# Filler matmuls on the tensor engine during the last combine batch and before the second expert block

A Trainium2 kernel in raw Bass, reviewed for correctness before it was run.

## The reference

~~~python
import numpy as np
import jax
import jax.numpy as jnp
def _softmax(x, axis=-1):
    return jax.nn.softmax(x, axis=axis)
def _gelu(x):
    return jax.nn.gelu(x, approximate=True)
def _silu(x):
    return jax.nn.silu(x)
def _sigmoid(x):
    return jax.nn.sigmoid(x)
def _layernorm(x, axis=-1, eps=1e-05):
    m = jnp.mean(x, axis=axis, keepdims=True)
    v = jnp.var(x, axis=axis, keepdims=True)
    return (x - m) / jnp.sqrt(v + eps)
def _scatter_add(tgt, idx, src, axis=0):
    return tgt.at[idx].add(src)
def _segment_sum(src, seg, n):
    return jax.ops.segment_sum(src, seg, n)
kernel_name = 'mk_xattn_ffn_d2_seqx_r4_0dec0f'
def setup_inputs(seed: int=0):
    np.random.seed(seed)
    _w = jnp.asarray
    def _rec_inputs():
        import jax
        import jax.numpy as jnp
        _rk = jax.random.key(seed)
        x = 7.22e-05 + 1 * jax.random.normal(jax.random.fold_in(_rk, 1), (4, 512, 512), jnp.float32)
        _lenS = 512 - jax.random.randint(jax.random.fold_in(_rk, 7), (4,), 0, max(1, 512 // 4) + 1, jnp.int32)
        _lenS2 = 512 - jax.random.randint(jax.random.fold_in(_rk, 8), (4,), 0, max(1, 512 // 4) + 1, jnp.int32)
        _ctx_1024P = jax.random.normal(jax.random.fold_in(_rk, 11), (4, 16, 256), jnp.float32)
        _ctx_1024c = jax.random.dirichlet(jax.random.fold_in(_rk, 511), 0.3 * jnp.ones((16,), jnp.float32), (4, 512))
        _ctx_1024t = jnp.einsum('bsk,bkd->bsd', _ctx_1024c, _ctx_1024P)
        _ctx_1024t = _ctx_1024t * jax.lax.rsqrt(jnp.mean(jnp.square(_ctx_1024t)) + 1e-12) * 0.953939
        ctx_1024 = 2.81802e-05 + 1.00001 * (_ctx_1024t + 0.3 * jax.random.normal(jax.random.fold_in(_rk, 611), (4, 512, 256), jnp.float32))
        return (x, ctx_1024)
    x, ctx_1024 = _rec_inputs()
    def _L0_xattn_setup():
        import jax, jax.numpy as jnp
        import numpy as np
        key = jax.random.key(seed)
        ks = jax.random.split(key, 6)
        B, L, N, C, D = (8, 128, 512, 256, 128)
        return {'teacher_logits': jax.random.normal(ks[0], (B, L, N), dtype=jnp.float32), 'teacher_features': jax.random.normal(ks[1], (B, N, C), dtype=jnp.float32), 'Wq': jax.random.normal(ks[2], (D, C), dtype=jnp.float32) * (1.0 / np.sqrt(C)), 'bq': jnp.zeros((D,), dtype=jnp.float32), 'Wk': jax.random.normal(ks[3], (D, C), dtype=jnp.float32) * (1.0 / np.sqrt(C)), 'bk': jnp.zeros((D,), dtype=jnp.float32)}
    _L0_xattn_all = _L0_xattn_setup()
    _L0_xattn_in = {k: v for k, v in _L0_xattn_all.items() if k in ('Wq', 'bq', 'Wk', 'bk')}
    del _L0_xattn_all
    def _L0_ffn_setup():
        import jax, jax.numpy as jnp
        import numpy as np
        B, T, D, F, E, K = (2, 256, 512, 192, 16, 2)
        key = jax.random.key(seed)
        k0, k1, k2, k3, k4 = jax.random.split(key, 5)
        scale = 0.02
        return {'x': jax.random.normal(k0, (B, T, D), dtype=jnp.float32), 'router_w': jax.random.normal(k1, (D, E), dtype=jnp.float32) * scale, 'gate_w': jax.random.normal(k2, (E, D, F), dtype=jnp.float32) * scale, 'up_w': jax.random.normal(k3, (E, D, F), dtype=jnp.float32) * scale, 'down_w': jax.random.normal(k4, (E, F, D), dtype=jnp.float32) * scale}
    _L0_ffn_all = _L0_ffn_setup()
    _L0_ffn_in = {k: v for k, v in _L0_ffn_all.items() if k in ('router_w', 'gate_w', 'up_w', 'down_w')}
    del _L0_ffn_all
    def _L1_xattn_setup():
        import jax, jax.numpy as jnp
        import numpy as np
        B_, L_, D_MODEL = (4, 512, 256)
        D_STATE, D_CONV, EXPAND = (16, 4, 2)
        D_INNER = EXPAND * D_MODEL
        DT_RANK = (D_MODEL + 15) // 16
        def silu(x):
            return x * jax.nn.sigmoid(x)
        key = jax.random.key(seed)
        ks = jax.random.split(key, 10)
        f32 = jnp.float32
        hidden_states = jax.random.normal(ks[0], (B_, L_, D_MODEL), dtype=f32)
        z = jax.random.normal(ks[1], (B_, D_INNER, L_), dtype=f32)
        in_proj_w = jax.random.normal(ks[2], (D_INNER, D_MODEL), dtype=f32) * 0.02
        conv_w = jax.random.normal(ks[3], (D_INNER, 1, D_CONV), dtype=f32) * 0.1
        conv_b = jax.random.normal(ks[4], (D_INNER,), dtype=f32) * 0.02
        x_proj_w = jax.random.normal(ks[5], (DT_RANK + 2 * D_STATE, D_INNER), dtype=f32) * 0.02
        dt_proj_w = jax.random.uniform(ks[6], (D_INNER, DT_RANK), dtype=f32, minval=-DT_RANK ** (-0.5), maxval=DT_RANK ** (-0.5))
        dt = jnp.exp(jax.random.uniform(ks[7], (D_INNER,), dtype=f32, minval=np.log(0.001), maxval=np.log(0.1)))
        dt_proj_b = jnp.log(jnp.expm1(dt))
        A_log = jnp.log(jnp.broadcast_to(jnp.arange(1, D_STATE + 1, dtype=f32), (D_INNER, D_STATE)))
        D = jnp.ones((D_INNER,), f32)
        return {'hidden_states': hidden_states, 'z': z, 'in_proj_w': in_proj_w, 'conv_w': conv_w, 'conv_b': conv_b, 'x_proj_w': x_proj_w, 'dt_proj_w': dt_proj_w, 'dt_proj_b': dt_proj_b, 'A_log': A_log, 'D': D}
    _L1_xattn_all = _L1_xattn_setup()
    _L1_xattn_in = {k: v for k, v in _L1_xattn_all.items() if k in ('in_proj_w', 'conv_w', 'conv_b', 'x_proj_w', 'dt_proj_w', 'dt_proj_b', 'A_log', 'D')}
    del _L1_xattn_all
    def _L1_ffn_setup():
        import jax, jax.numpy as jnp
        import numpy as np
        B, S, D = (2, 1024, 512)
        E, DFF = (8, 2048)
        TOP_K = 2
        key = jax.random.key(seed)
        ks = jax.random.split(key, 4)
        scale_in = 1.0 / np.sqrt(D)
        scale_ff = 1.0 / np.sqrt(DFF)
        return {'hidden_states': jax.random.normal(ks[0], (B, S, D), dtype=jnp.float32), 'gate_w': jax.random.normal(ks[1], (E, D), dtype=jnp.float32) * scale_in, 'w1': jax.random.normal(ks[2], (E, D, DFF), dtype=jnp.float32) * scale_in, 'b1': jnp.zeros((E, DFF), dtype=jnp.float32), 'w2': jax.random.normal(ks[3], (E, DFF, D), dtype=jnp.float32) * scale_ff, 'b2': jnp.zeros((E, D), dtype=jnp.float32)}
    _L1_ffn_all = _L1_ffn_setup()
    _L1_ffn_in = {k: v for k, v in _L1_ffn_all.items() if k in ('gate_w', 'w1', 'b1', 'w2', 'b2')}
    del _L1_ffn_all
    return {'x': x, 'ctx_1024': ctx_1024, 'L0_xattn_Wq': _L0_xattn_in['Wq'], 'L0_xattn_bq': _L0_xattn_in['bq'], 'L0_xattn_Wk': _L0_xattn_in['Wk'], 'L0_xattn_bk': _L0_xattn_in['bk'], 'L0_ffn_router_w': _L0_ffn_in['router_w'], 'L0_ffn_gate_w': _L0_ffn_in['gate_w'], 'L0_ffn_up_w': _L0_ffn_in['up_w'], 'L0_ffn_down_w': _L0_ffn_in['down_w'], 'L1_xattn_in_proj_w': _L1_xattn_in['in_proj_w'], 'L1_xattn_conv_w': _L1_xattn_in['conv_w'], 'L1_xattn_conv_b': _L1_xattn_in['conv_b'], 'L1_xattn_x_proj_w': _L1_xattn_in['x_proj_w'], 'L1_xattn_dt_proj_w': _L1_xattn_in['dt_proj_w'], 'L1_xattn_dt_proj_b': _L1_xattn_in['dt_proj_b'], 'L1_xattn_A_log': _L1_xattn_in['A_log'], 'L1_xattn_D': _L1_xattn_in['D'], 'L1_ffn_gate_w': _L1_ffn_in['gate_w'], 'L1_ffn_w1': _L1_ffn_in['w1'], 'L1_ffn_b1': _L1_ffn_in['b1'], 'L1_ffn_w2': _L1_ffn_in['w2'], 'L1_ffn_b2': _L1_ffn_in['b2']}
def reference(x, ctx_1024, L0_xattn_Wq, L0_xattn_bq, L0_xattn_Wk, L0_xattn_bk, L0_ffn_router_w, L0_ffn_gate_w, L0_ffn_up_w, L0_ffn_down_w, L1_xattn_in_proj_w, L1_xattn_conv_w, L1_xattn_conv_b, L1_xattn_x_proj_w, L1_xattn_dt_proj_w, L1_xattn_dt_proj_b, L1_xattn_A_log, L1_xattn_D, L1_ffn_gate_w, L1_ffn_w1, L1_ffn_b1, L1_ffn_w2, L1_ffn_b2):
    import jax
    import jax.numpy as jnp
    def _L0_xattn_ref(teacher_logits, teacher_features, Wq, bq, Wk, bk):
        import jax, jax.numpy as jnp
        import numpy as np
        query = jnp.einsum('bnc,dc->bnd', teacher_features, Wq) + bq
        key = jnp.einsum('bnc,dc->bnd', teacher_features, Wk) + bk
        energy = jnp.einsum('bnd,bmd->bnm', query, key)
        attention = jax.nn.softmax(energy, axis=-1)
        x_m = jnp.einsum('bln,bmn->blm', teacher_logits, attention)
        return x_m
    def _L0_ffn_ref(x, router_w, gate_w, up_w, down_w):
        import jax, jax.numpy as jnp
        import numpy as np
        B, T, D, F, E, K = (2, 256, 512, 192, 16, 2)
        scores = jnp.einsum('btd,de->bte', x, router_w).astype(jnp.float32)
        probs = jax.nn.softmax(scores, axis=-1)
        routing_weights, routing_idx = jax.lax.top_k(probs, K)
        routing_weights = routing_weights / jnp.sum(routing_weights, axis=-1, keepdims=True)
        routing_weights = routing_weights.astype(x.dtype)
        one_hot = jax.nn.one_hot(routing_idx, E, dtype=x.dtype)
        combine = jnp.einsum('btk,btke->bte', routing_weights, one_hot)
        g = jnp.einsum('btd,edf->ebtf', x, gate_w)
        u = jnp.einsum('btd,edf->ebtf', x, up_w)
        h = jax.nn.silu(g) * u
        expert_out = jnp.einsum('ebtf,efd->ebtd', h, down_w)
        out = jnp.einsum('ebtd,bte->btd', expert_out, combine)
        return out
    def _L1_xattn_ref(hidden_states, z, in_proj_w, conv_w, conv_b, x_proj_w, dt_proj_w, dt_proj_b, A_log, D):
        import jax, jax.numpy as jnp
        import numpy as np
        B_, L_, D_MODEL = (4, 512, 256)
        D_STATE, D_CONV, EXPAND = (16, 4, 2)
        D_INNER = EXPAND * D_MODEL
        DT_RANK = (D_MODEL + 15) // 16
        def silu(x):
            return x * jax.nn.sigmoid(x)
        Bsz, L, _ = hidden_states.shape
        d_inner, _, d_conv = conv_w.shape
        dt_rank = dt_proj_w.shape[1]
        d_state = A_log.shape[1]
        x = jnp.einsum('bld,ed->bel', hidden_states, in_proj_w)
        xc = jax.lax.conv_general_dilated(x, conv_w, window_strides=(1,), padding=[(d_conv - 1, 0)], feature_group_count=d_inner, dimension_numbers=('NCH', 'OIH', 'NCH'))
        x = silu(xc + conv_b[None, :, None])
        x_dbl = jnp.einsum('bdl,ed->bel', x, x_proj_w)
        dt_low, Bm, Cm = jnp.split(x_dbl, [dt_rank, dt_rank + d_state], axis=1)
        dt = jnp.einsum('brl,dr->bdl', dt_low, dt_proj_w)
        dt = jax.nn.softplus(dt + dt_proj_b[None, :, None])
        A = -jnp.exp(A_log)
        dt_t = jnp.moveaxis(dt, -1, 0)
        B_t = jnp.moveaxis(Bm, -1, 0)
        C_t = jnp.moveaxis(Cm, -1, 0)
        u_t = jnp.moveaxis(x, -1, 0)
        def step(state, inp):
            d, b, c, u = inp
            dA = jnp.exp(d[..., None] * A)
            state = state * dA + (d * u)[..., None] * b[:, None, :]
            y = jnp.einsum('bdn,bn->bd', state, c)
            return (state, y)
        state0 = jnp.zeros((Bsz, d_inner, d_state), x.dtype)
        _, ys = jax.lax.scan(step, state0, (dt_t, B_t, C_t, u_t))
        y = jnp.moveaxis(ys, 0, 2)
        y = y + D[None, :, None] * x
        y = y * silu(z)
        return jnp.swapaxes(y, 1, 2)
    def _L1_ffn_ref(hidden_states, gate_w, w1, b1, w2, b2):
        import jax, jax.numpy as jnp
        import numpy as np
        B, S, D = (2, 1024, 512)
        E, DFF = (8, 2048)
        TOP_K = 2
        b, s, d = hidden_states.shape
        x = hidden_states.reshape(-1, d)
        router_logits = x @ gate_w.T
        _, sel = jax.lax.top_k(router_logits.sum(axis=0), TOP_K)
        rw = jax.nn.softmax(router_logits[:, sel].astype(jnp.float32), axis=1)
        rw = rw.astype(x.dtype)
        w1s, b1s = (w1[sel], b1[sel])
        w2s, b2s = (w2[sel], b2[sel])
        h = jax.nn.gelu(jnp.einsum('nd,kdf->knf', x, w1s) + b1s[:, None, :])
        y = jnp.einsum('knf,kfd->knd', h, w2s) + b2s[:, None, :]
        out = jnp.einsum('nk,knd->nd', rw, y)
        return out.reshape(b, s, -1)
    x = x + _L0_xattn_ref(_layernorm(x, axis=-1), ctx_1024, L0_xattn_Wq, L0_xattn_bq, L0_xattn_Wk, L0_xattn_bk)
    x = x + _L0_ffn_ref(_layernorm(x, axis=-1), L0_ffn_router_w, L0_ffn_gate_w, L0_ffn_up_w, L0_ffn_down_w)
    x = x + _L1_xattn_ref(ctx_1024, _layernorm(x, axis=-1), L1_xattn_in_proj_w, L1_xattn_conv_w, L1_xattn_conv_b, L1_xattn_x_proj_w, L1_xattn_dt_proj_w, L1_xattn_dt_proj_b, L1_xattn_A_log, L1_xattn_D)
    x = x + _L1_ffn_ref(_layernorm(x, axis=-1), L1_ffn_gate_w, L1_ffn_w1, L1_ffn_b1, L1_ffn_w2, L1_ffn_b2)
    return x
_drawn_inputs = setup_inputs
def setup_inputs(seed=0):
    import zlib
    import numpy as np
    out = dict(_drawn_inputs(seed))
    spreads = {'L0_xattn_bq': (0.0, 0.1),
     'L0_xattn_bk': (0.0, 2.0),
     'L1_xattn_D': (1.0, 0.6),
     'L1_ffn_b1': (0.0, 0.408),
     'L1_ffn_b2': (0.0, 0.279)}
    factors = {'L0_ffn_router_w': 3.497,
     'L0_ffn_gate_w': 3.325,
     'L0_ffn_up_w': 3.277,
     'L0_ffn_down_w': 3.269,
     'L1_xattn_in_proj_w': 3.667,
     'L1_xattn_conv_w': 3.742,
     'L1_xattn_conv_b': 8.0,
     'L1_xattn_x_proj_w': 8.0,
     'L1_xattn_dt_proj_w': 8.0,
     'L1_xattn_dt_proj_b': 8.0,
     'L1_xattn_A_log': 8.0}
    for name, (base, spread) in spreads.items():
        noise = np.random.default_rng([zlib.crc32(name.encode()), seed]).standard_normal(out[name].shape)
        drawn = base * np.exp(spread * noise) if base else spread * noise
        out[name] = jnp.asarray(drawn.astype(out[name].dtype))
    for name, factor in factors.items():
        out[name] = (out[name] * factor).astype(out[name].dtype)
    return out
~~~

## The kernel before

This version passed the check below.

Parts that the change does not touch are left out, as marked.

~~~python
from contextlib import ExitStack, contextmanager
import concourse.bass as bass
from concourse import mybir
ALU = mybir.AluOpType
ACT = mybir.ActivationFunctionType
AX = mybir.AxisListType.X
F32 = mybir.dt.float32
F32R = mybir.dt.float32r
I32 = mybir.dt.int32
U32 = mybir.dt.uint32
ds = bass.ds
P = 128
EPS = 1e-5
TOP = 2
DMA = 16
PAIR = 2
WQ = 4
class Steps:
    def __init__(self, eng, sem):
        self.eng, self.sem, self.n, self.base = eng, sem, 0, 0
    def mark(self, ins):
        ins.then_inc(self.sem, 1)
        self.n += 1
    def wait(self, apart=None):
        if apart:
            apart(self.eng, self.sem, self.base + self.n)
        else:
            self.eng.wait_ge(self.sem, self.base + self.n)
    @contextmanager
# ... lines 30 to 36 left out
def build_program(nc, x, ctx, Wq, bq, Wk, bk, router_w, gate_w, up_w, down_w, in_w, conv_w, conv_b,
                  xp_w, dtp_w, dtp_b, A_log, D_skip, gate2_w, w1, b1, w2, b2, out):
    B, L, DM = x.shape
    C = ctx.shape[2]
    CK = C // P
    T = L // P
    NT = B * T
    K = DM // P
    E, _, F = gate_w.shape
    FH = F // 2
    NS = A_log.shape[1]
    DI = in_w.shape[0]
    DC = DI // P
    R = dtp_w.shape[1]
    TAPS = conv_w.shape[2]
    XD = R + 2 * NS
    E2, _, FF = w1.shape
    FT = FF // P
    SLOT_TILES = B * L * TOP // P + E
    SLOTS = SLOT_TILES * P
    NP = NS // PAIR
    UB = DC * NP
    HP = NP // 2
    GB = 2 * DC
# ... lines 61 to 64 left out
    def dram(name, shape):
        return nc.dram_tensor(name, shape, F32, kind="Internal").ap()
# ... lines 67 to 74 left out
    with top:
        def sem(name):
            return top.enter_context(nc.semaphore(name))
        def sb(stack, name, shape, dt=F32):
            return stack.enter_context(nc.sbuf_tensor(name, shape, dt))
        DA = [top.enter_context(nc.psum_tensor(f"decay{i}", [P, PAIR, L], F32)) for i in range(2)]
        PS = [DA[i // 2][:, i % 2, :] for i in range(4)]
        PS += [top.enter_context(nc.psum_tensor(f"bank{i}", [P, 512], F32))[:] for i in range(4, 8)]
        YS, TURN, UP, DOWN = PS[4:8]
        ident = sb(top, "ident", [P, P])
        ones = sb(top, "ones", [P, P])
        gate2T = sb(top, "gate2T", [P, K, E2])
        minus_half = sb(top, "minus_half", [P, T])
        stats = sb(top, "stats", [P, T, 6])
# ... lines 89 to 96 left out
        zero = sb(top, "zero", [P, PAIR, 1])
        logits = sb(top, "logits", [P, NT, E2])
        rwf = sb(top, "rwf", [P, TOP, NT])
        lidx = sb(top, "lidx", [P, 8], U32)
        a = ExitStack()
        DT = sb(a, "DT", [P, B, DC, L])
        DTU = sb(a, "DTU", [P, B, DC, L])
        U = sb(a, "U", [P, DC, L])
# ... lines 105 to 111 left out
        SC = sb(a, "SC", [P, NT, E])
# ... lines 113 to 118 left out
        XP = sb(s, "XP", [P, DC, L + TAPS - 1])
        XH = sb(s, "XH", [P, DC, L])
        ZZ = sb(s, "ZZ", [P, DC, L])
        ND = sb(s, "ND", [P, DC, L])
        RL = sb(s, "RL", [P, DC, L])
# ... lines 124 to 133 left out
        nat_dtp = sb(w, "nat_dtp", [P, DC, R])
        nat_g2 = sb(w, "nat_g2", [E2, DM])
        nat_A = sb(w, "nat_A", [P, DC, NS])
        nat_ctx = sb(w, "nat_ctx", [P, NT, C])
        w.close()
        q = ExitStack()
        QKT = sb(q, "QKT", [P, 2, L])
        XNT = sb(q, "XNT", [P, K, L])
        ATT = sb(q, "ATT", [P, K, L])
        PR = sb(q, "PR", [P, T, L])
        X1A = sb(q, "X1A", [P, T, DM])
        XN1 = sb(q, "XN1", [P, T, DM])
        XN = sb(q, "XN", [P, T, DM])
        XB = sb(q, "XB", [P, T, DM])
# ... lines 148 to 154 left out
        S = [sb(m, f"S{j}", [P, PAIR, L]) for j in range(NP)]
# ... lines 156 to 161 left out
        IF = sb(r, "IF", [P, TOP, NT])
        OH = sb(r, "OH", [P, TOP, NT, E])
        MM = sb(r, "MM", [P, NT, E])
        PX = sb(r, "PX", [P, NT + 1, E])
        PO = sb(r, "PO", [P, NT, E])
        PSEL = sb(r, "PSEL", [P, TOP, NT, E])
# ... lines 168 to 189 left out
        WGU = [sb(f, f"WGU{i}", [P, 2, K, F]) for i in range(2)]
        WD = [sb(f, f"WD{i}", [FH, 2, DM]) for i in range(2)]
        XG = [sb(f, f"XG{i}", [P, DM]) for i in range(2)]
        XGT = [sb(f, f"XGT{i}", [P, K, P]) for i in range(2)]
        gcol = [sb(f, f"gcol{i}", [P, 1], I32) for i in range(2)]
        TG = [sb(f, f"TG{i}", [P, F]) for i in range(2)]
        HH = [sb(f, f"HH{i}", [P, F]) for i in range(2)]
        HT = [sb(f, f"HT{i}", [FH, 2, P]) for i in range(2)]
        YT = sb(f, "YT", [P, DM])
# ... lines 199 to 206 left out
        ZT = sb(g, "ZT", [P, T, DM])
# ... lines 208 to 212 left out
        shift3 = sb(g, "shift3", [P, T])
        tsum = sb(g, "tsum", [P, E2])
        lsum = sb(g, "lsum", [P, E2])
        lmax = sb(g, "lmax", [P, 8])
        lidf = sb(g, "lidf", [P, TOP])
        lsel = sb(g, "lsel", [P, TOP, NT])
        loh = sb(g, "loh", [P, TOP, E2])
        ltmp = sb(g, "ltmp", [P, TOP, NT, E2])
        lme = sb(g, "lme", [P, NT])
        lden = sb(g, "lden", [P, NT])
# ... lines 223 to 231 left out
        HF = [sb(h, f"HF{i}", [P, L]) for i in range(2)]
        HFH = [sb(h, f"HFH{i}", [P, L], F32R) for i in range(2)]
        HFL = [sb(h, f"HFL{i}", [P, L], F32R) for i in range(2)]
        O = sb(h, "O", [P, T, DM])
# ... lines 236 to 238 left out
        XS = sb(h, "XS", [P, K // 2, L])
        XSH = [sb(h, f"XSH{i}", [P, K, L], F32R) for i in range(2)]
        XSL = [sb(h, f"XSL{i}", [P, K, L], F32R) for i in range(2)]
# ... lines 242 to 381 left out
        setup = [
# ... lines 383 to 388 left out
            ([nat_dtp[:, c, :] for c in range(DC)], P, R, dtpT[:]),
            ([nat_g2[:, k * P:(k + 1) * P] for k in range(K)], E2, P, gate2T[:].rearrange("p k e -> p (k e)")),
        ]
        NAT_LOADS, SMALL_LOADS = 3, 11
        AHEAD = 6
        ALL = B * UB
        cuts = [AHEAD + (ALL - AHEAD) * j // SLOT_TILES for j in range(SLOT_TILES + 1)]
        def units(j):
            return list(range(HP, AHEAD)) if j < 0 else list(range(cuts[j], cuts[j + 1])) if j < SLOT_TILES else []
        def split(j):
            us = units(j)
            ends = [i + 1 for i, u in enumerate(us) if u % HP == HP - 1 and i + 1 < len(us)]
            at = ends[0] if ends else (len(us) + 1) // 2
            return us[:at], us[at:], bool(ends)
        def bu(u):
# ... lines 404 to 406 left out
        def _(sp):
# ... lines 408 to 441 left out
            with sp.Fori(0, B - 1) as b:
                sequence_transfers(b, False)
            sequence_transfers(B - 1, True)
            def last_use(j):
                return j // HP * (UB // 2) + (DC - 1) * HP + j % HP + 1
# ... lines 447 to 483 left out
            def rows_of(j):
                lo, hi = (cuts[j - 1] if j else 0), cuts[j]
                for b in range(1, B):
                    for p in range(NP):
# ... lines 488 to 528 left out
            sp.wait_ge(lidx_ready, 1)
            ev = [sp.value_load(lidx[0:1, k:k + 1], min_val=0, max_val=E2 - 1) for k in range(TOP)]
            FQ = FF // WQ
            def load_w1(k, lo, hi, done):
# ... lines 533 to 546 left out
            for k in range(TOP):
                for i in range(WQ):
# ... lines 549 to 556 left out
                    if k or i:
                        load_w1(k, i * FQ + (0 if i else P), (i + 1) * FQ, w1_loaded[i])
                        load_w2(k, i * FQ + (0 if i else P), (i + 1) * FQ, w2_loaded[i])
            for tb in range(B):
                if tb + 1 < B:
# ... lines 562 to 571 left out
        def _(pool):
            step = Steps(pool, pool_step)
            pool.memset(zero[:], 0.0).then_inc(const_ready, 1)
            step.mark(pool.memset(ident[:], 0.0))
            step.mark(pool.memset(ones[:], 1.0))
            step.wait()
            pool.affine_select(out=ident[:], in_=ident[:], compare_op=ALU.not_equal, fill=1.0, base=0,
                               pattern=[[-1, P]], channel_multiplier=1).then_inc(const_ready, 1)
            pool.memset(minus_half[:], -0.5).then_inc(const_ready, 1)
            pool.iota(iota_e[:], pattern=[[1, E]], base=0, channel_multiplier=0,
                      allow_small_or_imprecise_dtypes=True).then_inc(const_ready, 1)
            pool.memset(XP[:], 0.0).then_inc(const_ready, 1)
            def rstd_of(count, ready, done):
# ... lines 585 to 596 left out
            pool.wait_ge(dt_ready, B)
            pool.affine_select(out=tri[:], in_=ones[:], compare_op=ALU.is_gt, fill=0.0, base=0,
                               pattern=[[1, P]], channel_multiplier=-1).then_inc(const_ready, 1)
            pool.iota(iota_j[:], pattern=[[1, SLOT_TILES]], base=0, channel_multiplier=0,
                      allow_small_or_imprecise_dtypes=True).then_inc(const_ready, 1)
            pool.iota(tokid[:], pattern=[[P, NT]], base=0, channel_multiplier=1,
                      allow_small_or_imprecise_dtypes=True).then_inc(const_ready, 1)
            pool.iota(iota_r[:], pattern=[[1, P]], base=0, channel_multiplier=0,
                      allow_small_or_imprecise_dtypes=True).then_inc(const_ready, 1)
            def dbu(b, u):
                _, c, j = place(u)
# ... lines 608 to 646 left out
            def norm_z(b):
                scale_and_shift(2 * b if b else 1, vare2[b % 2], means[b % 2], rstd2[b % 2], shift[b % 2],
                                var2_ready, b + 1, rstd2_ready)
            def combine_pool(b):
# ... lines 651 to 655 left out
                if b + 2 < B:
                    pool.wait_ge(x2_ready, (b + 2) * T)
                    gather_y(b + 2, 1, Y2, b * TOP + (2 * TOP + 2))
                scale_and_shift(2 * b + 3 if b + 1 < B else 2 * B, vare3, mean3, rstd3, shift3,
                                var3_ready, b + 1, rstd3_ready)
            pool.wait_ge(yt_stored, SLOT_TILES * DMA + DMA)
# ... lines 662 to 684 left out
        def _(act):
# ... lines 686 to 735 left out
            with act.Fori(0, B - 1) as b:
                sequence_act(b, False)
            sequence_act(B - 1, True)
            act.wait_ge(diff_ready, 1)
            act.activation(ex[:], diff[:], ACT.Exp).then_inc(ex_ready, 1)
# ... lines 741 to 772 left out
            def take_y(b, g):
                c = g % DC
                wait_apart(act, s_summed, b * UB + (g + 1) * HP)
                if g < DC:
                    act.copy(U[:, c, :], YS[:]).then_inc(y_ready, 1)
                else:
                    act.copy(DTU[:, ds(b, 1), c, :].rearrange("p b l -> p (b l)"), YS[:]).then_inc(y_ready, 1)
            def scales(us):
# ... lines 781 to 832 left out
            def combine_act(b):
# ... lines 834 to 846 left out
                act.copy(logits[:, b * T:(b + 1) * T, :],
                         PS[6][:, 0:T * E2].rearrange("p (t e) -> p t e", t=T)).then_inc(lg_copied, 1)
            silu_z(0)
            for b in range(B):
# ... lines 851 to 888 left out
        def _(dve):
# ... lines 890 to 973 left out
            with step.loop(B - 1, 3 * DC + 2 + 4 + 2 * T) as b:
                sequence_dve(b, False)
            sequence_dve(B - 1, True)
            def do(ins):
                step.mark(ins)
# ... lines 979 to 1013 left out
            do(dve.tensor_copy(tiles[:], cnti[:]))
            do(dve.tensor_tensor_scan(incl[:], ones[:, 0:E], tiles[:], 0.0, ALU.mult, ALU.add))
            do(dve.tensor_tensor(off[:], incl[:], tiles[:], ALU.subtract))
            do(dve.tensor_scalar(off[:], off[:], float(P), None, ALU.mult))
# ... lines 1018 to 1146 left out
            dve.wait_ge(lsum_ready, 1)
            do(dve.tensor_copy(lsum[:], PS[7][:, 0:E2]))
            do(dve.max(lmax[:], lsum[:]))
            dve.max_index(lidx[:], lmax[:], lsum[:]).then_inc(lidx_ready, 1)
            dve.wait_ge(lidx_ready, 1)
            do(dve.tensor_copy(lidf[:], lidx[:, 0:TOP]))
            for k in range(TOP):
                ins = dve.tensor_scalar(loh[:, k, :], iota_e[:, 0:E2], lidf[:, k:k + 1], None, ALU.is_equal)
            do(ins)
            for k in range(TOP):
                ins = dve.tensor_tensor(ltmp[:, k], logits[:], loh[:, k:k + 1, :].to_broadcast([P, NT, E2]), ALU.mult)
            do(ins)
            for k in range(TOP):
# ... lines 1160 to 1178 left out
                                          ALU.subtract).then_inc(hfl_ready, 1)
                        if f == FT - 4 and tb + 1 < B:
                            split_x(tb + 1, e)
                    dve.wait_ge(o_loaded, tb * DMA + DMA)
                    dve.wait_ge(b2_loaded, TOP * DMA)
                    for t in range(T):
                        w = rwf[:, ds(e, 1), tb * T + t:tb * T + t + 1].rearrange("p e t -> p (e t)")
                        dve.scalar_tensor_tensor(O[:, t, :], b2b[:, ds(e, 1), :].rearrange("p e d -> p (e d)"), w,
                                                 O[:, t, :], ALU.mult, ALU.add).then_inc(ob_ready, 1)
                    dve.wait_ge(down2_done, it + (FT + 2))
                    for t in range(T):
                        w = rwf[:, ds(e, 1), tb * T + t:tb * T + t + 1].rearrange("p e t -> p (e t)")
                        dve.wait_ge(ob_ready, e * T + (tb * (TOP * T) + t + 1))
                        ins = dve.scalar_tensor_tensor(O[:, t, :], PS[t][:], w, O[:, t, :], ALU.mult, ALU.add)
                    ins.then_inc(y2_added, 1)
                    dve.wait_ge(y2_added, e + (tb * TOP + 2))
        @block.tensor
        def _(pe):
            pe.wait_ge(nat_loaded, NAT_LOADS * DMA)
            pe.wait_ge(const_ready, 2)
            for i, (srcs, parts_in, parts, dst) in enumerate(setup):
                if i >= 2:
                    pe.wait_ge(set_c, i - 1)
                if i == 1 + CK:
                    pe.wait_ge(ctx_loaded, DMA)
                if i == 1 + CK + B * CK:
                    pe.wait_ge(small_loaded, SMALL_LOADS * DMA)
                w = dst.shape[1] // len(srcs)
                for k, src in enumerate(srcs):
                    ins = pe.transpose(PS[4 + i % 2][0:parts, k * w:(k + 1) * w], src, ident[0:parts_in, 0:parts_in])
                ins.then_inc(set_t, 1)
            pe.wait_ge(set_c, len(setup))
            def in_proj(b):
                for c in range(DC):
                    for k in range(CK):
                        ins = pe.matmul(PS[c][:], inT[:, k, c * P:(c + 1) * P], ctxT[:, k, ds(b * L, L)],
                                        start=(k == 0), stop=(k == CK - 1))
                    ins.then_inc(xin_ready, 1)
            def four_transposes(src, i, count):
                for k in range(K):
                    ins = pe.transpose(PS[4 + i % 2][:, k * P:(k + 1) * P], src[:, k * P:(k + 1) * P], ident[:])
                ins.then_inc(count, 1)
            def sequence_pe(b, last):
                for w in range(2):
                    for k in range(CK):
                        ins = pe.matmul(PS[6 + w][:], wqkT[:, w, k, :], ctxT[:, k, ds(b * L, L)],
                                        start=(k == 0), stop=(k == CK - 1))
                ins.then_inc(qk_ready, 1)
                def turn_values(t):
                    if t >= 2:
                        pe.wait_ge(t_copied, b * 12 + (t - 1))
                    four_transposes(XN[:, t, :], t, t_ready)
                pe.wait_ge(xn_ready, b + 1)
                turn_values(0)
                turn_values(1)
                pe.wait_ge(qk_copied, b * 2 + 2)
                for t in range(T):
                    if t >= 2:
                        pe.wait_ge(exp_ready, b * T + (t - 1))
                    pe.matmul(PS[6 + t % 2][:], QKT[:, 0, t * P:(t + 1) * P], QKT[:, 1, :],
                              start=True, stop=True).then_inc(e_ready, 1)
                for t in range(2, T):
                    turn_values(t)
                for t in range(T):
                    pe.wait_ge(p_ready, b * T + (t + 1))
                    pe.wait_ge(t_copied, b * 12 + (T + t - 1))
                    four_transposes(PR[:, t, :], t, t_ready)
                pe.wait_ge(t_copied, b * 12 + 2 * T)
                for t in range(T):
                    if t >= 2:
                        pe.wait_ge(x1_ready, b * T + (t - 1))
                    for k in range(K):
                        ins = pe.matmul(PS[6 + t % 2][:], XNT[:, k, t * P:(t + 1) * P], ATT[:, k, :],
                                        start=(k == 0), stop=(k == K - 1))
                    ins.then_inc(o_ready, 1)
                pe.wait_ge(u_ready, b + 1)
                for c in range(DC):
                    ins = pe.matmul(PS[0][0:XD, :], xpT[:, c, :], U[:, c, :], start=(c == 0), stop=(c == DC - 1))
                ins.then_inc(xd_ready, 1)
                pe.wait_ge(xd_copied, b + 1)
                for c in range(DC):
                    pe.matmul(PS[c][:], dtpT[:, c * P:(c + 1) * P], xdb[0:R, :],
                              start=True, stop=True).then_inc(dtp_ready, 1)
                pe.wait_ge(xn1_ready, b + 1)
                for t in range(T):
                    pe.wait_ge(t_copied, b * 12 + (2 * T + t - 1))
                    four_transposes(XN1[:, t, :], t, t_ready)
                pe.wait_ge(t_copied, b * 12 + 3 * T)
                for t in range(T):
                    for k in range(K):
                        ins = pe.matmul(PS[6][:, t * E:(t + 1) * E], XNT[:, k, t * P:(t + 1) * P], routerW[:, k, :],
                                        start=(k == 0), stop=(k == K - 1))
                ins.then_inc(score_ready, 1)
                pe.wait_ge(abs_ready, b * DC + DC)
                if not last:
                    in_proj(b + 1)
                pe.wait_ge(score_copied, b + 1)
            in_proj(0)
            with pe.Fori(0, B - 1) as b:
                sequence_pe(b, False)
            sequence_pe(B - 1, True)
            pe.wait_ge(mask_ready, 1)
            pe.wait_ge(const_ready, 6)
            pe.matmul(UP[:, 0:NT * E], tri[:], MM[:].rearrange("p t e -> p (t e)"), start=True, stop=True)
            pe.matmul(DOWN[:, 0:NT * E], ones[:], MM[:].rearrange("p t e -> p (t e)"), start=True,
                      stop=True).then_inc(rank_ready, 1)
            pe.wait_ge(hot_ready, 1 + TOP)
            for i in range(TOP * NT):
                ins = pe.matmul(TURN[:, 0:SLOT_TILES], row_hot[:, i, :],
                                tile_hot[:].rearrange("p k t j -> p (k t) j")[:, i, :],
                                start=(i == 0), stop=(i == TOP * NT - 1))
            ins.then_inc(slots_summed, 1)
            pe.sem_inc(xgt_ready, 2)
            pe.sem_inc(up_ready, 2)
            pe.sem_inc(down_ready, 2)
            def add_states(b, u):
                half, c, _ = place(u)
                i0, st = u % HP, S[u % NP]
                pe.wait_ge(hc_ready, b * UB + (u + 1))
                if i0 == 0 and not (isinstance(b, int) and b * UB + u == 0):
                    pe.wait_ge(y_ready, b * GB + u // HP)
                for i in range(PAIR):
                    for t in range(T):
                        ins = pe.matmul(YS[:, t * P:(t + 1) * P], st[:, i, t * P:(t + 1) * P], ident[:],
                                        start=(i0 + i + t == 0), stop=False, is_transpose=True, skip_group_check=True)
                if i0 == HP - 1 and half == 0:
                    pe.wait_ge(us_ready, b * DC + c + 1)
                    for t in range(T):
                        ins = pe.matmul(YS[:, t * P:(t + 1) * P], U[:, c, t * P:(t + 1) * P], ident[:],
                                        start=False, stop=True, is_transpose=True, skip_group_check=True)
                elif i0 == HP - 1:
                    ins = pe.matmul(YS[:], ident[:], U[:, c, :], start=False, stop=True, skip_group_check=True)
                ins.then_inc(s_summed, 1)
            def turn_x(j0, n):
                xg = XG[n % 2][:].rearrange("p (q k) -> p k q", k=K)
                pe.wait_ge(xg_loaded[n % 2], block_of(j0, DMA) + (n // 2 + 1) * DMA)
                if isinstance(j0, int) and j0 + n == 1:
                    pe.wait_ge(xgt_copied, 1)
                elif not (isinstance(j0, int) and j0 + n == 0):
                    pe.wait_ge(ht_copied, j0 + (n - 1))
                for k in range(K):
                    ins = pe.transpose(TURN[:, k * P:(k + 1) * P], xg[:, k, :], ident[:])
                ins.then_inc(xgt_ready, 1)
            def up(j0, n):
                pe.wait_ge(xgt_copied, j0 + (n + 1))
                pe.wait_ge(gu_loaded[n % 2], block_of(j0, 2 * DMA) + (n // 2 + 1) * 2 * DMA)
                for k in range(K):
                    ins = pe.matmul(UP[:, 0:2 * F].rearrange("p (g f) -> p g f", g=2), XGT[n % 2][:, k, :],
                                    WGU[n % 2][:, :, k, :], start=(k == 0), stop=(k == K - 1))
                ins.then_inc(up_ready, 1)
            def turn_h(j0, n, last):
                hh = HH[n % 2][:].rearrange("p (q k) -> p k q", k=2)
                pe.wait_ge(hh_ready, j0 + (n + 1))
                if not last:
                    pe.wait_ge(xgt_copied, j0 + (n + 2))
                for k in range(2):
                    ins = pe.transpose(TURN[0:FH, k * P:(k + 1) * P], hh[:, k, :], ident[:])
                ins.then_inc(ht_ready, 1)
            def down(j0, n):
                pe.wait_ge(ht_copied, j0 + (n + 1))
                pe.wait_ge(wd_loaded[n % 2], block_of(j0, DMA) + (n // 2 + 1) * DMA)
                pe.wait_ge(yt_ready, j0 + (n + 1))
                for k in range(2):
                    ins = pe.matmul(DOWN[:], HT[n % 2][:, k, :], WD[n % 2][:, k, :], start=(k == 0), stop=(k == 1))
                ins.then_inc(down_ready, 1)
            def block_of(j0, per):
                return j0 * (per // 2)
            for u in range(HP):
                add_states(0, u)
            pe.wait_ge(slots_ready, 1)
            turn_x(0, 0)
            up(0, 0)
            turn_x(0, 1)
            for j in range(SLOT_TILES):
                first, rest, _ = split(j - 1)
                turn_h(0, j, j == SLOT_TILES - 1)
                if j + 1 < SLOT_TILES:
                    up(0, j + 1)
                for u in first:
                    add_states(*bu(u))
                if j + 2 < SLOT_TILES:
                    turn_x(0, j + 2)
                for u in rest:
                    add_states(*bu(u))
                down(0, j)
            for u in units(SLOT_TILES - 1):
                add_states(*bu(u))
            def turn_gated(b):
                for c in range(DC):
                    pe.wait_ge(zt_ready, b * DC + (c + 1))
                    for t in range(T):
                        ins = pe.transpose(PS[t][:, c * P:(c + 1) * P], ZT[:, c, t * P:(t + 1) * P], ident[:])
                        if c == DC - 1:
                            ins.then_inc(gt_ready, 1)
            def logits_of(b, t):
                pe.wait_ge(t3_copied, b * T + t + 1)
                for k in range(K):
                    ins = pe.matmul(PS[6][:, t * E2:(t + 1) * E2], XT3[:, k, t * P:(t + 1) * P], gate2T[:, k, :],
                                    start=(k == 0), stop=(k == K - 1))
                return ins
            def combine_pe(b):
                if b + 1 < B:
                    pe.wait_ge(gated, b * T + T)
                    turn_gated(b + 1)
                if b:
                    pe.wait_ge(lg_copied, b)
                for t in range(T):
                    pe.wait_ge(xn3_ready, b * T + (t + 1))
                    if t >= 2:
                        pe.wait_ge(t3_copied, b * T + (t - 1))
                    four_transposes(ZN3[:, t, :], t, t3_ready)
                    if t:
                        logits_of(b, t - 1)
                logits_of(b, T - 1).then_inc(lg_ready, 1)
            pe.wait_ge(y_ready, B * GB)
            pe.sem_inc(t3_ready, T)
            turn_gated(0)
            for b in range(B):
                combine_pe(b)
            pe.wait_ge(tsum_ready, 1)
            pe.matmul(PS[7][:, 0:E2], ones[:], tsum[:], start=True, stop=True).then_inc(lsum_ready, 1)
            pe.wait_ge(b1_loaded, TOP * DMA)
            for k in range(TOP):
                ins = pe.transpose(PS[6][:, k * FT:(k + 1) * FT], b1n[:, k, :], ident[0:FT, 0:FT])
            ins.then_inc(b1_t, 1)
            pe.sem_inc(up2_ready, 2)
            pe.sem_inc(down2_done, 2)
            def expert_products(tb, half):
                wait_apart(pe, xs_split, tb * 2 + 2)
                with pe.Fori(0, TOP) as e:
                    it = pe.snap(tb * (TOP * FT) + e * FT)
                    def up(f):
                        pe.wait_ge(w1l_ready, it + (f + 1))
                        for k in range(K):
                            for i, (w, v) in enumerate(((W1H, XSH), (W1H, XSL), (W1L, XSH))):
                                ins = pe.matmul(PS[4 + f % 2][:], w[f % 2][:, k, :], v[half][:, k, :],
                                                start=(k == 0 and i == 0), stop=(k == K - 1 and i == 2))
                        ins.then_inc(up2_ready, 1)
                    def down(f):
                        pe.wait_ge(hfl_ready, it + (f + 1))
                        pe.wait_ge(w2l_ready, it + (f + 1))
                        if f == 0:
                            pe.wait_ge(y2_added, tb * TOP + e + 1)
                        for t in range(T):
                            for i, (u_, w) in enumerate(((HFH, W2H), (HFH, W2L), (HFL, W2H))):
                                ins = pe.matmul(PS[t][:], u_[f % 2][:, t * P:(t + 1) * P], w[f % 2][:],
                                                start=(f == 0 and i == 0), stop=(f == FT - 1 and i == 2))
                        ins.then_inc(down2_done, 1)
                    up(0)
                    for f in range(FT):
                        if f + 1 < FT:
                            up(f + 1)
                        down(f)
            with pe.Fori(0, B // 2) as pair:
                for half in range(2):
                    expert_products(pe.snap(pair * 2 + half), half)
_INS = ['x', 'ctx_1024', 'L0_xattn_Wq', 'L0_xattn_bq', 'L0_xattn_Wk', 'L0_xattn_bk', 'L0_ffn_router_w',
        'L0_ffn_gate_w', 'L0_ffn_up_w', 'L0_ffn_down_w', 'L1_xattn_in_proj_w', 'L1_xattn_conv_w',
        'L1_xattn_conv_b', 'L1_xattn_x_proj_w', 'L1_xattn_dt_proj_w', 'L1_xattn_dt_proj_b', 'L1_xattn_A_log',
        'L1_xattn_D', 'L1_ffn_gate_w', 'L1_ffn_w1', 'L1_ffn_b1', 'L1_ffn_w2', 'L1_ffn_b2']
def kernel(**inputs):
    import numpy as _np
    import concourse.bacc as _bacc
    from concourse import mybir as _mybir
    from concourse.bass_utils import run_bass_kernel_spmd as _run
    nc = _bacc.Bacc("TRN2", target_bir_lowering=False, num_devices=1)
    arrays, args = {}, []
    for name in _INS:
        a = _np.ascontiguousarray(inputs[name])
        arrays[f"in_{name}"] = a
        args.append(nc.dram_tensor(f"in_{name}", a.shape, _mybir.dt.from_np(a.dtype), kind="ExternalInput").ap())
    args.append(nc.dram_tensor("out_x", inputs["x"].shape, _mybir.dt.float32, kind="ExternalOutput").ap())
    build_program(nc, *args)
    r = _run(nc, [arrays], core_ids=[0])
    return r.results[0]["out_x"]
~~~

## The change

The tensor engine idles while the last batch's normalisation and the expert selection run, so its clock gate would fall back to half rate before the large expert products begin. The change adds a helper, `keep_busy`, that issues identity-by-ones matmuls into PSUM columns nobody reads. It runs before each transpose step of the last `combine_pe`, before the `tsum` product and after it. The first two groups write spare columns of `PS[7]`. The last group moves to `PS[0]`, so that the vector engine can read `PS[7]` undisturbed.

~~~diff
--- before.py
+++ after.py
@@ -1375,15 +1375,20 @@
                 for k in range(K):
                     ins = pe.matmul(PS[6][:, t * E2:(t + 1) * E2], XT3[:, k, t * P:(t + 1) * P], gate2T[:, k, :],
                                     start=(k == 0), stop=(k == K - 1))
                 return ins
+            def keep_busy(n, spare=PS[7]):
+                for _ in range(n):
+                    pe.matmul(spare[:, E2:E2 + P], ident[:], ones[:], start=True, stop=True)
             def combine_pe(b):
                 if b + 1 < B:
                     pe.wait_ge(gated, b * T + T)
                     turn_gated(b + 1)
                 if b:
                     pe.wait_ge(lg_copied, b)
                 for t in range(T):
+                    if b == B - 1:
+                        keep_busy(2 if t else 24)
                     pe.wait_ge(xn3_ready, b * T + (t + 1))
                     if t >= 2:
                         pe.wait_ge(t3_copied, b * T + (t - 1))
                     four_transposes(ZN3[:, t, :], t, t3_ready)
@@ -1394,10 +1399,12 @@
             pe.sem_inc(t3_ready, T)
             turn_gated(0)
             for b in range(B):
                 combine_pe(b)
+            keep_busy(4)
             pe.wait_ge(tsum_ready, 1)
             pe.matmul(PS[7][:, 0:E2], ones[:], tsum[:], start=True, stop=True).then_inc(lsum_ready, 1)
+            keep_busy(24, PS[0])
             pe.wait_ge(b1_loaded, TOP * DMA)
             for k in range(TOP):
                 ins = pe.transpose(PS[6][:, k * FT:(k + 1) * FT], b1n[:, k, :], ident[0:FT, 0:FT])
             ins.then_inc(b1_t, 1)
~~~

## The check

The check is the build for the chip, then a run in the instruction-level simulator with its race detector on. The run must end, and the outputs must be finite and agree with the reference within bounds. The ways it can end:

A. it passes
B. a data race: two accesses to the same memory (SBUF, PSUM or DRAM) that nothing orders, a PSUM bank conflict among them
C. a semaphore race: a wait that different increments can meet, or an increment or clear that is not ordered with a wait and can change what the wait sees
D. deadlock or hang: instructions wait on each other for ever, whether the build finds the cycle, the simulator stops, or the run times out
E. NaN or inf turns up in an output or on the way
F. wrong values: finite, but they differ from the reference by more than the check allows
G. a read of memory that was never written or still holds another tile's data, or an access out of bounds
H. the build refuses the kernel: no space, an operand or instruction that the hardware rules do not allow, or a check of the builder such as low-precision accumulation
I. the chip stops the program with an error

## The review, before the run

The filler signals no semaphore and waits on none. What can break is therefore its PSUM targets, its operands and the accumulation state of the two banks.

**`PS[7]` in the last `combine_pe`.**
- The target is `spare[:, E2:E2 + P]`, columns 8 to 135, and `PS[7]` is also `DOWN`.
- The last earlier writer is `down(0, SLOT_TILES - 1)`, on the same engine. Its reader turns `DOWN` into `YT`, which is then stored.
- Pool waits for all stores with `pool.wait_ge(yt_stored, SLOT_TILES * DMA + DMA)` before the combine work. The rows then flow through x2, the gated output and the normalisation to `xn3_ready`.
- PE reaches `b == B - 1` only after passing `pe.wait_ge(xn3_ready, b * T + (t + 1))` for batches 0 to 2. The last read of `DOWN` is thus ordered before the first filler, even though the 24 fillers at t = 0 precede the last batch's own wait.
- The combine phase uses `PS[0..3]` (`turn_gated`), `PS[4..5]` (`four_transposes`) and `PS[6]` (logits). No visible line touches bank 7 there.

**`PS[7]` around `tsum`.**
- `keep_busy(4)` precedes the `tsum` matmul, which carries `lsum_ready`. PE matmuls complete in program order, so `lsum_ready` also covers the fillers.
- DVE reads `PS[7][:, 0:E2]` after `dve.wait_ge(lsum_ready, 1)`. Columns 0 to 7 are disjoint from the filler, but disjoint columns alone would not prevent a collision: the Trainium skill's PSUM page guards by bank and quadrant.
- The code therefore switches to `keep_busy(24, PS[0])` after the `tsum` product. No PE write to bank 7 is in flight during DVE's copy.

**`PS[0]`, the place that deserves the least trust.**
- The last content is batch 3's `turn_gated` output. PE never waits directly for `gated` to reach B*T, because that wait sits under `if b + 1 < B`.
- Before this change, the next write to bank 0 was the first `down(f)`, behind `pe.wait_ge(y2_added, tb * TOP + e + 1)`. The filler runs ahead of that wait.
- It still follows `xn3_ready` at 16 (3*4 + 4) and `tsum_ready`. The normalised rows of batch 3 are computed from what is read out of `PS[0..3]`, and `tsum` from the logits of those rows. The read is closed by data dependence through semaphores.
- The remaining exposure is an elided ACT or DVE line that uses banks 0 to 3 or 7 as scratch. The visible expert code uses `PS[4 + f % 2]` for up and `PS[t]` for down, and DVE reads `PS[t]` only after `down2_done`.

**Accumulation state.**
- A start matmul clears the written bits of the whole bank on the quadrants it writes, for the filler all four, so an open group there would be damaged. None is open.
- The `tsum` product is a single start/stop matmul issued after the bank 7 fillers, and `DOWN` groups closed at `k == 1`.
- Bank 0 groups restart at `start=(f == 0 and i == 0)` over the full 512 columns, overwriting the filler. The open-ended `YS` chain is in `PS[4]`.

**Operands.**
- `ident` and `ones` live on the `top` stack, so no later arena reuses them.
- PE already waited for `const_ready`, and used both in earlier transposes and in the rank product. No write to them appears later.

**Shapes and build.**
- fp32 [128,128] by [128,128] gives 128 columns. 8 + 128 = 136 is below 512, so it stays inside one bank.
- Both `PS[7]` and `PS[0]` are access patterns that accept this slice. The default argument is bound after `PS` exists.

**Semaphores and deadlock.**
- Every increment total is unchanged. `up2_ready` and `down2_done` still receive their initial 2 from PE.
- The 58 added matmuls (24 + 6 + 4 + 24) only delay PE and cannot close a wait cycle.

**Numerics.** The filler values are finite ones, and nothing reads them.

A 0.93, B 0.03, C 0.01, D 0.01, E 0.002, F 0.008, G 0.002, H 0.006, I 0.002

Forecast: A

## The result

The version passed the check.

## An earlier try

An earlier version of this change failed with a data race:

~~~text
PsumBankConflict: PSUM bank conflict (core 0): DVE READ(bank7) and the earlier PE WRITE(bank7) both use PSUM bank 7, partitions 0-31, and nothing orders them: the earlier instruction is PE instruction #2422 and engine DVE is only synchronized with PE instructions through #2413. Two engines may not access one 2048-byte PSUM bank within the same 32-partition quadrant at the same time, reads included and whether or not their bytes overlap (here partitions 0-127 on PE and 0-127 on DVE): the bank is one single-ported RAM per partition and the hardware does not arbitrate. On trn2 the NEFF runs to completion and NRT reports TRAINIUM_NC_ERROR_TYPE_PSUM_COLLISION (NRT_EXEC_COMPLETED_WITH_ERR, code 1004), a colliding read can return corrupted data and a colliding Activation or DVE write is mostly dropped; measured for every pairing of a PE write, an Activation read or write and a DVE read or write in one block, clean across quadrants and across banks. Order the two with a semaphore wait, or put them on different banks. (neuron-cc's scheduler fences such pairs, in a pass concourse does not run; Tile serializes the accesses to each PSUM bank.)
[cut]
~~~

From that version to this one:

~~~diff
--- before.py
+++ after.py
@@ -1370,21 +1370,21 @@
                         ins = pe.transpose(PS[t][:, c * P:(c + 1) * P], ZT[:, c, t * P:(t + 1) * P], ident[:])
                         if c == DC - 1:
                             ins.then_inc(gt_ready, 1)
             def logits_of(b, t):
                 pe.wait_ge(t3_copied, b * T + t + 1)
                 for k in range(K):
                     ins = pe.matmul(PS[6][:, t * E2:(t + 1) * E2], XT3[:, k, t * P:(t + 1) * P], gate2T[:, k, :],
                                     start=(k == 0), stop=(k == K - 1))
                 return ins
-            def keep_busy(n):
+            def keep_busy(n, spare=PS[7]):
                 for _ in range(n):
-                    pe.matmul(PS[7][:, E2:E2 + P], ident[:], ones[:], start=True, stop=True)
+                    pe.matmul(spare[:, E2:E2 + P], ident[:], ones[:], start=True, stop=True)
             def combine_pe(b):
                 if b + 1 < B:
                     pe.wait_ge(gated, b * T + T)
                     turn_gated(b + 1)
                 if b:
                     pe.wait_ge(lg_copied, b)
                 for t in range(T):
                     if b == B - 1:
                         keep_busy(2 if t else 24)
@@ -1397,19 +1397,19 @@
                 logits_of(b, T - 1).then_inc(lg_ready, 1)
             pe.wait_ge(y_ready, B * GB)
             pe.sem_inc(t3_ready, T)
             turn_gated(0)
             for b in range(B):
                 combine_pe(b)
             keep_busy(4)
             pe.wait_ge(tsum_ready, 1)
             pe.matmul(PS[7][:, 0:E2], ones[:], tsum[:], start=True, stop=True).then_inc(lsum_ready, 1)
-            keep_busy(24)
+            keep_busy(24, PS[0])
             pe.wait_ge(b1_loaded, TOP * DMA)
             for k in range(TOP):
                 ins = pe.transpose(PS[6][:, k * FT:(k + 1) * FT], b1n[:, k, :], ident[0:FT, 0:FT])
             ins.then_inc(b1_t, 1)
             pe.sem_inc(up2_ready, 2)
             pe.sem_inc(down2_done, 2)
             def expert_products(tb, half):
                 wait_apart(pe, xs_split, tb * 2 + 2)
                 with pe.Fori(0, TOP) as e:
~~~

## Which parts matter

Each of these was run through the same check:

- the change without its part at lines 1386 to 1386 (from `pe.wait_ge(xn3_ready, b * T + (t + 1))`) of the kernel before: passed the check
- the change without its part at lines 1398 to 1400 (from `pe.wait_ge(tsum_ready, 1)`) of the kernel before: passed the check

## Why

The 58 added matmuls (24 + 2 + 2 + 2 in the last `combine_pe`, then 4, then 24) raise and await no semaphore. Their operands are not written again in the printed code, so the harm to look for is in the two banks they write. What matters is who else touches those banks and when.

**Bank 7 after the `tsum` product.** This place decided the outcome. The product carries `.then_inc(lsum_ready, 1)`, and DVE answers with `dve.wait_ge(lsum_ready, 1)` and `do(dve.tensor_copy(lsum[:], PS[7][:, 0:E2]))`. Nothing printed makes the PE instructions issued right behind the product wait for that copy.

The earlier try issued `keep_busy(24)` there, into columns 8 to 135 of `PS[7]`. It failed with a `PsumBankConflict`. DVE's read and PE instruction #2422 met in bank 7, while DVE was synchronised with PE only through #2413. The message says reads count "whether or not their bytes overlap", so moving the filler clear of columns 0 to 7 bought nothing. `keep_busy(24, PS[0])` puts the same stream on a bank DVE is not reading at that point. The change of bank is the only difference between the failing and the passing version.

**Bank 7 before the `tsum` product.** `keep_busy(4)` and the fillers of the last batch stay in `PS[7]`. They precede the product in PE program order, and the Trainium skill's PSUM page says matmuls complete in that order. DVE's wait on `lsum_ready` therefore covers them.

On the other side lie the last reads of `DOWN`, the same bank. By the time PE reaches `b == B - 1` it has passed the `xn3_ready` waits of batches 0 to 2. The Pool line `pool.wait_ge(yt_stored, SLOT_TILES * DMA + DMA)` shows that Pool awaits the stores. The reader of `DOWN` itself is left out; the clean run is what shows the chain holds.

**Bank 0.** Its previous content is the last batch's `turn_gated` output. PE's direct wait, `pe.wait_ge(gated, b * T + T)`, stops at batch 2 and so reaches only 12 of 16. What stands between the readers and the filler is `pe.wait_ge(xn3_ready, b * T + (t + 1))`, which reaches 16, and `pe.wait_ge(tsum_ready, 1)`. Issuing the `PS[0]` filler straight after `turn_gated(B - 1)` would have put it ahead of those waits, with nothing printed ordering it behind the readers (not run).

The next user of bank 0 is `down(0)` on the same engine. Its first matmul has `start=(f == 0 and i == 0)` over all 512 columns, so no filler value reaches a sum.

**Accumulation bits.** A `start=True` matmul clears the bits of its whole bank on the quadrants it writes, here all four. No group is open in either bank when a filler runs: in bank 7 the `DOWN` groups end at `k == 1` and the `tsum` product, a single matmul with `start=True, stop=True`, comes after the fillers there; in bank 0 the last writes are the transposes of `turn_gated`, which accumulate nothing.

**Runs with a part left out.** The version without the fillers in `combine_pe` passed, and so did the version without the 4 and the 24 around `tsum`. Each group is therefore harmless without the other, and neither orders anything the kernel needs.

**Not settled.** No run shown measures time, so whether the filler keeps the clock up or shortens the kernel is open. The readers of banks 0 and 7 in the left-out lines are known only through the clean runs.

## On a chip

The race detector applies the bank and quadrant rule that the Trainium skill's PSUM page reports as measured on trn2, so the pass speaks for bank safety on these orderings. Whether 24 + 6 + 4 + 24 small matmuls keep the array at full rate through these waits rests on nothing shown, and needs a profile on a chip.

## The review in hindsight

The forecast was right. The step that decided it was reading the `tsum` area by bank rather than by column: "disjoint columns alone would not prevent a collision", followed by the observation that `keep_busy(24, PS[0])` leaves no PE write to bank 7 in flight during DVE's copy. The earlier try failed at that hazard.

The review also found that PE never awaits `gated` for the last batch and looked for another chain, ending at `xn3_ready` 16 and `tsum_ready`. It called that read "closed" although the readers of `PS[0..3]` are not printed. It did mark the place as the least trusted and named the elided lines as the remaining exposure. The clean run supports the chain.

## What to carry to other kernels

When filler or warm-up matmuls are added, list for each group the last access to its bank by another engine before it and the next one after it, reads and writes alike, by bank and quadrant; spare columns of a bank and quadrant that another engine is accessing are not spare. A semaphore on a product covers the matmuls before it and nothing after it, so filler issued behind a signalled product needs a bank or quadrant that no other engine is using then, or a wait for the reader, or a reader that waits on an increment of the last filler instead. Before borrowing a bank, also check that no accumulation group is open there and that its next real use overwrites the columns it reads, for example by beginning with a start matmul over them.
